# A change to a kernel

A Trainium2 kernel in Tile for eight cores. Each change is traced through the code before it is run; then its result is given, and at the end why.

## The reference

~~~python
import numpy as np
import jax
import jax.numpy as jnp
def _softmax(x, axis=-1):
    return jax.nn.softmax(x, axis=axis)
def _gelu(x):
    return jax.nn.gelu(x, approximate=True)
def _silu(x):
    return jax.nn.silu(x)
def _sigmoid(x):
    return jax.nn.sigmoid(x)
def _layernorm(x, axis=-1, eps=1e-5):
    m = jnp.mean(x, axis=axis, keepdims=True)
    v = jnp.var(x, axis=axis, keepdims=True)
    return (x - m) / jnp.sqrt(v + eps)
def _scatter_add(tgt, idx, src, axis=0):
    return tgt.at[idx].add(src)
def _segment_sum(src, seg, n):
    return jax.ops.segment_sum(src, seg, n)
kernel_name = 'mk_conv_preact_d1_conv_nchw128_9bf02f'
def setup_float32(seed: int = 0):
    np.random.seed(seed)
    _w = jnp.asarray
    def _rec_inputs():
        import jax
        import jax.numpy as jnp
        _gk = jax.random.key(0)
        x = -0.000296 + 1 * jax.random.normal(jax.random.fold_in(_gk, 1), (160, 128, 32, 32), jnp.float32)
        return x
    x = _rec_inputs()
    def _L0_conv_setup():
        import jax, jax.numpy as jnp
        import numpy as np
        N = 5
        IN_CH = 128
        OUT_CH = 128
        K = 3
        STRIDE = 1
        PAD = 1
        RES_DENOS = (3.0, 5.0)
        def _ste_floor(v):
            return v + jax.lax.stop_gradient(jnp.floor(v) - v)
        key = jax.random.key(0)
        kx, ku = jax.random.split(key)
        D = IN_CH * OUT_CH * K * K
        x = jax.random.normal(kx, (160, IN_CH, 32, 32), dtype=jnp.float32)
        U = jax.random.normal(ku, (N, D), dtype=jnp.float32) * jnp.sqrt(2.0 / D).astype(jnp.float32)
        return {'x': x, 'U': U}
    _L0_conv_all = _L0_conv_setup()
    _L0_conv_in = {k: v for k, v in _L0_conv_all.items() if k in ('U', )}
    del _L0_conv_all
    return {
        "x": x,
        "L0_conv_U": _L0_conv_in["U"],
    }
def reference_float32(x, L0_conv_U):
    import jax
    import jax.numpy as jnp
    def _L0_conv_ref(x, U):
        import jax, jax.numpy as jnp
        import numpy as np
        N = 5
        IN_CH = 128
        OUT_CH = 128
        K = 3
        STRIDE = 1
        PAD = 1
        RES_DENOS = (3.0, 5.0)
        def _ste_floor(v):
            return v + jax.lax.stop_gradient(jnp.floor(v) - v)
        beta = jnp.max(U)
        alpha = jnp.min(U)
        s1 = (beta - alpha) / RES_DENOS[0]
        v1 = s1 * _ste_floor(U / s1)
        s2 = s1 / RES_DENOS[1]
        v2 = s2 * _ste_floor((U - v1) / s2)
        w = (v1 + v2).reshape(OUT_CH * N, IN_CH, K, K)
        B, C, H, W = x.shape
        xb = x.reshape(B // N, N * C, H, W)
        act = jax.lax.conv_general_dilated(xb, w, window_strides=(STRIDE, STRIDE), padding=[(PAD, PAD), (PAD, PAD)], dimension_numbers=('NCHW', 'OIHW', 'NCHW'), feature_group_count=N)
        b2, c2, h2, w2 = act.shape
        return act.reshape(b2 * N, c2 // N, h2, w2)
    def _gn(v, G=32, eps=1e-5):
        B_, C_, H_, W_ = v.shape
        g = v.reshape(B_, G, C_ // G, H_, W_)
        m = jnp.mean(g, axis=(2, 3, 4), keepdims=True)
        s = jnp.var(g, axis=(2, 3, 4), keepdims=True)
        return ((g - m) / jnp.sqrt(s + eps)).reshape(v.shape)
    def _ln_c(v, eps=1e-6):
        m = jnp.mean(v, axis=1, keepdims=True)
        s = jnp.var(v, axis=1, keepdims=True)
        return (v - m) / jnp.sqrt(s + eps)
    def _ln_t(v, eps=1e-5):
        m = jnp.mean(v, axis=-1, keepdims=True)
        s = jnp.var(v, axis=-1, keepdims=True)
        return (v - m) / jnp.sqrt(s + eps)
    def _to_tokens(v):
        B_, C_, H_, W_ = v.shape
        return v.reshape(B_, C_, H_ * W_).transpose(0, 2, 1)
    def _from_tokens(t, like):
        B_, C_, H_, W_ = like.shape
        return t.transpose(0, 2, 1).reshape(B_, C_, H_, W_)
    x = x + _L0_conv_ref(_gn(x), L0_conv_U)
    return x
def setup_inputs():
    return {k: jnp.asarray(v).astype(jnp.bfloat16) for k, v in setup_float32(0).items()}
def reference(**inputs):
    out = reference_float32(**{k: v.astype(jnp.float32) for k, v in inputs.items()})
    return jax.tree.map(lambda v: v.astype(jnp.bfloat16), out)
~~~

## The kernel

This version passes the check below.

~~~python
import concourse.bass as bass
import concourse.tile as tile
from concourse import mybir
from concourse.libnrt import get_dma_mask_from_physical, logical_to_physical_core_id, PhysicalAddress
from concourse.masks import make_identity
BF = mybir.dt.bfloat16
F32 = mybir.dt.float32
ET = mybir.EngineType
ALU = mybir.AluOpType
ACTF = mybir.ActivationFunctionType
AX = mybir.AxisListType
N_ARMS = 256
COUNTS = (4, 4, 5, 5, 5)
SLOTS = 4
MAGIC = 1.5 * 2.0**23
AHEAD = 6
def input_shard_spec():
    return {}
POS = [(s, p) for s in range(5) for p in range(COUNTS[s])]
FIRST = [sum(COUNTS[:s]) for s in range(5)]
N_POS = len(POS)
def image_of(rank, j):
    s, p = POS[j]
    shared = 7 * COUNTS[s]
    q = shared + p if rank == 0 else 7 * p + rank - 1
    if q >= 32:
        return None
    return 5 * q + s
OWN = sum(image_of(0, j) is not None for j in range(N_POS))
MSGS = [([j], h, 2 * j + h) for j in range(3) for h in range(2)] + [([3], None, 6)]
for _j in range(4, N_POS, 2):
    MSGS.append(([j for j in (_j, _j + 1) if j < N_POS], None, (0, 1, 7, 8)[_j // 2 % 4]))
N_SEM = 9
DIES = (range(1, 4), range(4, 8))
def kernel(tc, ins, outs):
    nc = tc.nc
    x_d = ins["x"].rearrange("b c h w -> c b (h w)")
    u_d = ins["L0_conv_U"].rearrange("n (o k) -> n o k", o=128)
    u_flat = ins["L0_conv_U"].rearrange("n k -> (n k)")
    out_d = outs[0].rearrange("b c h w -> c b (h w)")
    share = 5 * 128 * 1152 // 8
    with (
        tc.sbuf_pool(name="keep", bufs=1) as keep,
        tc.sbuf_pool(name="work", bufs=3) as work,
        tc.psum_pool(name="ps_t", bufs=3) as ps_t,
        tc.psum_pool(name="ps_c", bufs=4) as ps_c,
        tc.psum_pool(name="ps_s", bufs=1) as ps_s,
        tc.manual_schedule(engines={ET.PE, ET.Activation, ET.DVE, ET.SP, ET.Pool}),
    ):
        recv = keep.tile([128, 7, SLOTS * 2048], BF, name="recv")
        every = keep.tile([2, 8, 1], F32, name="every")
        xt = [keep.tile([128, 2048], BF, name=f"x_{i}") for i in range((N_POS + 1) // 2)]
        def part(t, j, h=None):
            at = 1024 * (j % 2)
            return t[:, at : at + 1024] if h is None else t[:, at + 512 * h : at + 512 * h + 512]
        def xs(j, h=None):
            return part(xt[j // 2], j, h)
        ut = [keep.tile([128, 1152], BF, name=f"u_{s}") for s in range(5)]
        wt = [keep.tile([128, 9, 128], BF, name=f"w_{s}") for s in range(5)]
        xp = [keep.tile([128, 34, 34], BF, name=f"xp_{i}") for i in range(4)]
        piece = keep.tile([128, share // 128], BF, name="piece")
        with tc.collective(
            replica_groups=[list(range(8))],
            shared_outs=[recv[:], every[:]],
            sems=7 * N_SEM + 3,
        ) as cc:
            arrived = lambda r, m: cc.sems[(r - 1) * N_SEM + MSGS[m][2]]
            ack = cc.sems[7 * N_SEM : 7 * N_SEM + 2]
            every_sem = cc.sems[7 * N_SEM + 2]
            def load(items, ranged=False):
                for arm in tc.SwitchCoreId([ET.SP], n=N_ARMS):
                    r = arm.logical % 8
                    if ranged:
                        mine = u_flat[r * share : (r + 1) * share].rearrange("(p f) -> p f", p=128)
                        nc.sync.dma_start(out=piece[:], in_=mine)
                    for it in items:
                        if isinstance(it, tuple):
                            if r:
                                nc.sync.dma_start(out=ut[it[1]][:], in_=u_d[it[1]])
                        elif image_of(r, it) is not None:
                            nc.sync.dma_start(out=xs(it), in_=x_d[:, image_of(r, it), :])
            def gate(it):
                dst = ut[it[1]] if isinstance(it, tuple) else xs(it)
                nc.vector.memset(dst[:, :2], 0.0)
            load([0], ranged=True)
            nc.sync.dma_start(out=ut[0][:], in_=u_d[0])
            load([1])
            nc.sync.dma_start(out=ut[1][:], in_=u_d[1])
            warm = keep.tile([128, 512], BF, name="warm")
            nc.vector.memset(warm[:], 0.0)
            ones2 = keep.tile([2, 128], BF, name="ones2")
            nc.vector.memset(ones2[:], 1.0)
            half = keep.tile([128, 1], F32, name="half")
            nc.vector.memset(half[:], -0.5 + 2.0**-20)
            eps = keep.tile([128, 1], F32, name="eps")
            nc.vector.memset(eps[:], 1e-5)
            gmask = keep.tile([128, 128], F32, name="gmask")
            nc.vector.memset(gmask[:], 0.25)
            for t in xp:
                nc.vector.memset(t[:, 0:34:33, :], 0.0)
                nc.vector.memset(t[:, :, 0:34:33], 0.0)
            ident = keep.tile([128, 128], BF, name="ident")
            make_identity(nc, ident[:])
            ident15 = keep.tile([128, 128], BF, name="ident15")
            nc.vector.tensor_scalar(out=ident15[:], in0=ident[:], scalar1=15.0, scalar2=None, op0=ALU.mult)
            g3 = gmask[:].rearrange("p (g k) -> p g k", k=4)
            nc.gpsimd.affine_select(
                out=g3, in_=g3, pattern=[[-4, 32], [0, 4]], compare_op=ALU.is_ge,
                fill=0.0, base=0, channel_multiplier=1,
            )
            nc.gpsimd.affine_select(
                out=g3, in_=g3, pattern=[[4, 32], [0, 4]], compare_op=ALU.is_ge,
                fill=0.0, base=3, channel_multiplier=-1,
            )
            gmask8 = keep.tile([128, 128], F32, name="gmask8")
            nc.gpsimd.tensor_scalar(out=gmask8[:], in0=gmask[:], scalar1=0.5, scalar2=0.0, op0=ALU.mult, op1=ALU.add)
            for s in range(2, 5):
                nc.gpsimd.memset(ut[s][:].bitcast(F32), 0.0)
            root = keep.tile([128, 1], F32, name="root")
            nc.scalar.activation(out=root[:], in_=eps[:], func=ACTF.Sqrt)
            def warm_up(n):
                for _ in range(n):
                    pd = ps_c.tile([128, 512], F32, name="ps")
                    nc.tensor.matmul(pd[:], lhsT=warm[:, :128], rhs=warm[:], start=True, stop=True)
            u3 = [u[:].rearrange("p (i t) -> p i t", t=9) for u in ut]
            turned, scaled = {}, {}
            def w_turn(s, c):
                pw = ps_t.tile([128, 3, 128], F32, name="pw")
                for t in range(3):
                    nc.tensor.matmul(pw[:, t, :], lhsT=u3[s][:, :, 3 * c + t], rhs=ident15[:], start=True, stop=True)
                turned[s, c] = pw
            def w_scale(s, a, b, on_dve=False):
                tf = work.tile([128, b - a, 128], F32, name="tf")
                src = turned[s, a // 3][:, a % 3 : a % 3 + b - a, :]
                if on_dve:
                    nc.vector.tensor_scalar(
                        out=tf[:], in0=src, scalar1=inv[:], scalar2=half[:], op0=ALU.mult, op1=ALU.add
                    )
                else:
                    nc.scalar.activation(out=tf[:], in_=src, func=ACTF.Identity, bias=half[:], scale=inv[:])
                scaled[s, a] = tf
            def w_round(s, a, b):
                tf = scaled.pop((s, a))
                nc.vector.tensor_scalar(
                    out=wt[s][:, a:b, :], in0=tf[:], scalar1=MAGIC, scalar2=-MAGIC, op0=ALU.add, op1=ALU.add
                )
            def bn(j, mv, i):
                st = work.tile([128, 2, 6], F32, name="st")
                for h in range(2):
                    nc.vector.bn_stats(out=st[:, h, :], in_=xs(j, h))
                nc.vector.bn_aggr(out=mv[:, i, :], in_=st[:])
                nc.vector.scalar_tensor_tensor(
                    out=mv[:, i, 1:2], in0=mv[:, i, 0:1], scalar=mv[:, i, 0:1], in1=mv[:, i, 1:2],
                    op0=ALU.mult, op1=ALU.add,
                )
            def spread(mv, n):
                pg = ps_s.tile([128, n, 2], F32, name="pt")
                nc.tensor.matmul(pg[:], lhsT=gmask[:], rhs=mv[:], start=True, stop=True)
                return pg
            junk = keep.tile([128, 1024], BF, name="junk")
            def sums(src, mv, i):
                n = src.shape[1]
                for k, func, scale in ((0, ACTF.Identity, 1.0 / 1024), (1, ACTF.Square, 1.0 / 32)):
                    nc.scalar.activation(
                        out=junk[:, :n], in_=src, func=func, scale=scale, accum_out=mv[:, i, k : k + 1]
                    )
            def deviation(pg, n):
                gm = work.tile([128, n, 2], F32, name="gm")
                nc.vector.tensor_copy(out=gm[:], in_=pg[:])
                var = work.tile([128, n], F32, name="var")
                for i in range(n):
                    nc.vector.scalar_tensor_tensor(
                        out=var[:, i : i + 1], in0=gm[:, i, 0:1], scalar=gm[:, i, 0:1], in1=gm[:, i, 1:2],
                        op0=ALU.mult, op1=ALU.subtract,
                    )
                nc.vector.tensor_scalar(
                    out=var[:], in0=var[:], scalar1=0.0, scalar2=-1.0, op0=ALU.min, op1=ALU.mult
                )
                std = work.tile([128, n], F32, name="std")
                nc.scalar.activation(out=std[:], in_=var[:], func=ACTF.Sqrt, bias=eps[:])
                return gm, std
            def scale_bias(gm, std, n):
                rstd = work.tile([128, n], F32, name="rstd")
                nc.vector.reciprocal(out=rstd[:], in_=std[:])
                nb = work.tile([128, n], F32, name="nb")
                nc.vector.scalar_tensor_tensor(
                    out=nb[:], in0=gm[:, :, 0], scalar=-1.0, in1=rstd[:], op0=ALU.mult, op1=ALU.mult
                )
                return [(rstd[:, i : i + 1], nb[:, i : i + 1]) for i in range(n)]
            def normalise(j, ab):
                nc.scalar.activation(
                    out=xp[j % len(xp)][:, 1:33, 1:33], in_=xs(j).rearrange("p (h w) -> p h w", w=32),
                    func=ACTF.Identity, bias=ab[1], scale=ab[0],
                )
            warm_up(8)
            mm = keep.tile([128, 2], BF, name="mm")
            folds = []
            for i, op in enumerate((ALU.max, ALU.min)):
                fold = keep.tile([128, 360], BF, name=f"fold_{i}")
                nc.vector.tensor_tensor(out=fold[:], in0=piece[:, :360], in1=piece[:, 360:], op=op)
                folds.append(fold)
            for i, op in enumerate((ALU.max, ALU.min)):
                nc.vector.tensor_reduce(out=mm[:, i : i + 1], in_=folds[i][:], axis=AX.X, op=op, negate=i == 1)
            pt = ps_c.tile([2, 128], F32, name="ps")
            nc.tensor.matmul(pt[:], lhsT=mm[:], rhs=ident[:], start=True, stop=True)
            rm = keep.tile([2, 1], F32, name="rm")
            nc.vector.tensor_reduce(out=rm[:], in_=pt[:], axis=AX.X, op=ALU.max)
            cc.remote_dma_broadcast_einops(every[:], rm[:], remote_sem=every_sem, repeat="R p f -> S p R f")
            cc.wait_inc(every_sem, 16, acquire=[every[:]])
            for j in range(N_POS):
                if any(image_of(r, j) is None for r in range(8)):
                    nc.gpsimd.memset(xs(j).bitcast(F32), 0.0)
            gate(2)
            load(range(2, OWN))
            half0 = keep.tile([128, 1, 2], F32, name="half0")
            sums(xs(0, 0), half0, 0)
            mv1 = keep.tile([128, 1, 2], F32, name="mv1")
            nc.scalar.activation(
                out=junk[:], in_=xs(1), func=ACTF.Identity, scale=1.0 / 1024, accum_out=mv1[:, 0, 0:1]
            )
            st0 = keep.tile([128, 6], F32, name="st0")
            nc.vector.bn_stats(out=st0[:], in_=xs(0, 1))
            mv0 = keep.tile([128, 1, 2], F32, name="mv0")
            nc.vector.bn_aggr(out=mv0[:, 0, :], in_=st0[:])
            nc.vector.scalar_tensor_tensor(
                out=mv0[:, 0, 1:2], in0=mv0[:, 0, 0:1], scalar=mv0[:, 0, 0:1], in1=mv0[:, 0, 1:2],
                op0=ALU.mult, op1=ALU.add,
            )
            for c in range(3):
                w_turn(0, c)
            pg = ps_s.tile([128, 1, 2], F32, name="pt")
            nc.tensor.matmul(pg[:], lhsT=gmask[:], rhs=half0[:], start=True, stop=False)
            nc.tensor.matmul(pg[:], lhsT=gmask8[:], rhs=mv0[:], start=False, stop=True)
            warm_up(3)
            mean0 = keep.tile([128, 1], F32, name="mean0")
            nc.vector.tensor_copy(out=mean0[:], in_=pg[:, 0, 0:1])
            var0 = keep.tile([128, 1], F32, name="var0")
            nc.vector.scalar_tensor_tensor(
                out=var0[:], in0=mean0[:], scalar=mean0[:], in1=pg[:, 0, 1:2], op0=ALU.mult, op1=ALU.subtract,
            )
            nc.vector.tensor_scalar(out=var0[:], in0=var0[:], scalar1=0.0, scalar2=-1.0, op0=ALU.min, op1=ALU.mult)
            std0 = keep.tile([128, 1], F32, name="std0")
            nc.scalar.activation(out=std0[:], in_=var0[:], func=ACTF.Sqrt, bias=eps[:])
            nc.scalar.activation(
                out=junk[:], in_=xs(1), func=ACTF.Square, scale=1.0 / 32, accum_out=mv1[:, 0, 1:2]
            )
            rstd0 = keep.tile([128, 1], F32, name="rstd0")
            nc.vector.reciprocal(out=rstd0[:], in_=std0[:])
            nc.vector.tensor_scalar(
                out=xp[0][:, 1:18, 1:33], in0=xs(0)[:, : 17 * 32].rearrange("p (h w) -> p h w", w=32),
                scalar1=mean0[:], scalar2=rstd0[:], op0=ALU.subtract, op1=ALU.mult,
            )
            top = keep.tile([2, 1], BF, name="top")
            nc.vector.tensor_reduce(out=top[:], in_=every[:].rearrange("p r f -> p (r f)"), axis=AX.X, op=ALU.max)
            pr = ps_c.tile([128, 1], F32, name="ps")
            nc.tensor.matmul(pr[:], lhsT=ones2[:], rhs=top[:], start=True, stop=True)
            warm_up(3)
            inv = keep.tile([128, 1], F32, name="inv")
            nc.vector.reciprocal(out=inv[:], in_=pr[:])
            w_scale(0, 0, 3, on_dve=True)
            w_scale(0, 3, 6)
            w_round(0, 0, 3)
            nb0 = keep.tile([128, 1], F32, name="nb0")
            nc.vector.scalar_tensor_tensor(
                out=nb0[:], in0=mean0[:], scalar=-1.0, in1=rstd0[:], op0=ALU.mult, op1=ALU.mult
            )
            w_scale(0, 6, 9)
            w_round(0, 3, 6)
            nc.scalar.activation(
                out=xp[0][:, 18:33, 1:33], in_=xs(0)[:, 17 * 32 :].rearrange("p (h w) -> p h w", w=32),
                func=ACTF.Identity, bias=nb0[:], scale=rstd0[:],
            )
            w_round(0, 6, 9)
            s2 = keep.tile([128, 1], F32, name="s2")
            nc.vector.tensor_scalar(out=s2[:], in0=pr[:], scalar1=1.0 / 15.0, scalar2=None, op0=ALU.mult)
            norm = {}
            before = [[] for _ in range(2 * N_POS)]
            amid = [[] for _ in range(2 * N_POS)]
            box = {}
            def at(where, k, f, *a, **kw):
                where[k].append(lambda: f(*a, **kw))
            def measure(js):
                mv = box[js[0]] = work.tile([128, len(js), 2], F32, name="mv")
                bn(js[0], mv, 0)
                if len(js) > 1:
                    sums(xs(js[1]), mv, 1)
            def finish(js):
                box[js[0]] = deviation(spread(box[js[0]], len(js)), len(js))
            def settle(js):
                for j, ab in zip(js, scale_bias(*box[js[0]], len(js))):
                    norm[j] = ab
            def norm_late(j):
                normalise(j, norm[j])
            box[1] = mv1
            finish([1])
            at(before, 1, settle, [1])
            at(before, 1, norm_late, 1)
            for j in range(2, N_POS, 2):
                js = [i for i in (j, j + 1) if i < N_POS]
                k = max(1, 2 * j - 4)
                at(before, k, measure, js)
                at(amid, k + 1, finish, js)
                at(before, k + 2, settle, js)
                at(before, k + 2, norm_late, j)
                if len(js) > 1:
                    at(before, k + 3, norm_late, j + 1)
            for s in range(1, 5):
                for c in range(3):
                    k = 2 * FIRST[s] - 6 + c
                    at(before, k, w_turn, s, c)
                    at(before, k, w_scale, s, 3 * c, 3 * c + 3)
                    at(before, k + 1, w_round, s, 3 * c, 3 * c + 3)
            early, late = [("u", 2), 8, 9, 10, 11, 12], [13, ("u", 3), 14, 15, 16, 17, 18, ("u", 4), 19, 20, 21, 22]
            for i, it in enumerate(early):
                at(before, 1 + i, gate, it)
            at(before, 8, load, early)
            for i, it in enumerate(late):
                at(before, 8 + i, gate, it)
            at(before, 19, load, late)
            for j in range(N_POS):
                s, _ = POS[j]
                pad = xp[j % len(xp)]
                for h in range(2):
                    for f in before[2 * j + h]:
                        f()
                    ps = ps_c.tile([128, 512], F32, name="ps")
                    for t in range(9):
                        if t == 5:
                            for f in amid[2 * j + h]:
                                f()
                        dy, dx = divmod(t, 3)
                        nc.tensor.matmul(
                            ps[:].rearrange("p (h w) -> p h w", w=32), lhsT=wt[s][:, t, :],
                            rhs=pad[:, 16 * h + dy : 16 * h + dy + 16, dx : dx + 32],
                            start=t == 0, stop=t == 8,
                        )
                    nc.vector.scalar_tensor_tensor(
                        out=xs(j, h), in0=ps[:], scalar=s2[:], in1=xs(j, h), op0=ALU.mult, op1=ALU.add
                    )
            def held(r, m):
                return [j for j in MSGS[m][0] if image_of(r, j) is not None]
            def columns(js, h, base=0):
                at = base + 1024 * (js[0] % 2)
                if h is not None:
                    return slice(at + 512 * h, at + 512 * h + 512)
                return slice(at, at + 1024 * len(js))
            def slot(js):
                return js[0] // 2 % SLOTS * 2048
            def bank(j):
                return j // 4
            for arm in tc.SwitchCoreId([ET.Pool, ET.SP], n=N_ARMS):
                me = arm.logical % 8
                chip = arm.logical - me
                phys = lambda rank: PhysicalAddress.from_phys(
                    logical_to_physical_core_id(chip + rank, arm.node_id_4), node_id=arm.node_id_4
                )
                if me:
                    to = phys(0)
                    mask = get_dma_mask_from_physical(arm.pa.phys, to.phys)
                    owned = 1
                    for m, (_, h, _) in enumerate(MSGS):
                        js = held(me, m)
                        if not js:
                            continue
                        if bank(js[0]) > owned:
                            owned = bank(js[0])
                            cc.wait_inc(ack[owned % 2], 1, block_collective=True)
                        cc.remote_dma(
                            recv[:, me - 1, columns(js, h, slot(js))], xt[js[0] // 2][:, columns(js, h)],
                            remote_sem=arrived(me, m), pid=to.pnc, routing_id=to.rid, dma_engine_mask=mask,
                        )
                else:
                    cc.wait_entry_barrier(synchronizes=[recv[:]])
                    def wait_for(r, m):
                        js, h = held(r, m), MSGS[m][1]
                        mask = get_dma_mask_from_physical(phys(r).phys, arm.pa.phys)
                        cc.wait_inc(
                            arrived(r, m), mask.bit_count(), acquire=[recv[:, r - 1, columns(js, h, slot(js))]]
                        )
                    def give_back(r, m):
                        done = bank(MSGS[m][0][0])
                        if m + 1 < len(MSGS) and bank(MSGS[m + 1][0][0]) == done:
                            return
                        if not any(bank(j) == done + 2 and image_of(r, j) is not None for j in range(N_POS)):
                            return
                        back = get_dma_mask_from_physical(arm.pa.phys, phys(r).phys)
                        at = done % 2 * 4096
                        cc.remote_sem_update(
                            ack[done % 2], pid=phys(r).pnc, routing_id=phys(r).rid,
                            dma_engine_mask=back & -back, release=[recv[:, r - 1, at : at + 4096]],
                        )
                    for m, (places, h, _) in enumerate(MSGS):
                        for j in held(0, m):
                            rows = slice(0, 1024) if h is None else slice(512 * h, 512 * h + 512)
                            nc.sync.dma_start(out=out_d[:, image_of(0, j), rows], in_=xs(j, h))
                        if len(places) == 1 and places[0] < 4:
                            j = places[0]
                            rows = slice(0, 1024) if h is None else slice(512 * h, 512 * h + 512)
                            for rs in DIES:
                                for r in rs:
                                    wait_for(r, m)
                                bs = [image_of(r, j) for r in rs]
                                nc.sync.dma_start(
                                    out=out_d[:, bs[0] : bs[-1] + 1 : 5, rows],
                                    in_=recv[:, rs[0] - 1 : rs[-1], columns([j], h, slot([j]))],
                                )
                                for r in rs:
                                    give_back(r, m)
                            continue
                        for r in range(1, 8):
                            js = held(r, m)
                            if not js:
                                continue
                            wait_for(r, m)
                            bs = [image_of(r, j) for j in js]
                            src = recv[:, r - 1, columns(js, h, slot(js))]
                            if len(bs) == 2 and bs[1] > bs[0]:
                                nc.sync.dma_start(
                                    out=out_d[:, bs[0] : bs[1] + 1 : bs[1] - bs[0], :],
                                    in_=src.rearrange("p (k n) -> p k n", k=2),
                                )
                            else:
                                for i, b in enumerate(bs):
                                    nc.sync.dma_start(out=out_d[:, b, :], in_=src[:, 1024 * i : 1024 * i + 1024])
                            give_back(r, m)
~~~

## The check

Each version is built for the chip and then run in the instruction-level simulator with its race detector on. The run must end, and the outputs must be finite and agree with the reference within bounds. A version can fail by a data race, a semaphore race, a deadlock, NaN or inf, wrong values, a read of memory that it has not written, or a refusal by the build. The simulator fills memory that was never written with NaN and refuses most reads of bytes that still belong to an earlier tile. Tile gives a tile its slot at its first write; tiles of one tag take their slots in the order in which the code first writes them, while other ready work may be reordered; a deadlock over slots is found when the kernel is built.

## Change 1, to the kernel above

~~~diff
--- before.py
+++ after.py
@@ -27,10 +27,10 @@
         return None
     return 5 * q + s
 OWN = sum(image_of(0, j) is not None for j in range(N_POS))
-MSGS = [([j], h, 2 * j + h) for j in range(3) for h in range(2)] + [([3], None, 6)]
-for _j in range(4, N_POS, 2):
+MSGS = [([j], h, 2 * j + h) for j in range(3) for h in range(2)] + [([j], None, 3 + j) for j in range(3, 8)]
+for _j in range(8, N_POS, 2):
     MSGS.append(([j for j in (_j, _j + 1) if j < N_POS], None, (0, 1, 7, 8)[_j // 2 % 4]))
-N_SEM = 9
+N_SEM = 11
 DIES = (range(1, 4), range(4, 8))
 def kernel(tc, ins, outs):
     nc = tc.nc
@@ -212,26 +212,34 @@
                     nc.gpsimd.memset(xs(j).bitcast(F32), 0.0)
             gate(2)
             load(range(2, OWN))
-            half0 = keep.tile([128, 1, 2], F32, name="half0")
-            sums(xs(0, 0), half0, 0)
-            mv1 = keep.tile([128, 1, 2], F32, name="mv1")
-            nc.scalar.activation(
-                out=junk[:], in_=xs(1), func=ACTF.Identity, scale=1.0 / 1024, accum_out=mv1[:, 0, 0:1]
-            )
-            st0 = keep.tile([128, 6], F32, name="st0")
-            nc.vector.bn_stats(out=st0[:], in_=xs(0, 1))
-            mv0 = keep.tile([128, 1, 2], F32, name="mv0")
-            nc.vector.bn_aggr(out=mv0[:, 0, :], in_=st0[:])
-            nc.vector.scalar_tensor_tensor(
-                out=mv0[:, 0, 1:2], in0=mv0[:, 0, 0:1], scalar=mv0[:, 0, 0:1], in1=mv0[:, 0, 1:2],
-                op0=ALU.mult, op1=ALU.add,
-            )
+            def bn_half(j, h):
+                st = keep.tile([128, 6], F32, name=f"st{j}")
+                nc.vector.bn_stats(out=st[:], in_=xs(j, h))
+                return st
+            def bn_moments(st, j):
+                mv = keep.tile([128, 1, 2], F32, name=f"mv{j}")
+                nc.vector.bn_aggr(out=mv[:, 0, :], in_=st[:])
+                nc.vector.scalar_tensor_tensor(
+                    out=mv[:, 0, 1:2], in0=mv[:, 0, 0:1], scalar=mv[:, 0, 0:1], in1=mv[:, 0, 1:2],
+                    op0=ALU.mult, op1=ALU.add,
+                )
+                return mv
+            def spread_halves(act, dve):
+                pg = ps_s.tile([128, 1, 2], F32, name="pt")
+                nc.tensor.matmul(pg[:], lhsT=gmask[:], rhs=act[:], start=True, stop=False)
+                nc.tensor.matmul(pg[:], lhsT=gmask8[:], rhs=dve[:], start=False, stop=True)
+                return pg
+            act0 = keep.tile([128, 1, 2], F32, name="act0")
+            sums(xs(0, 0), act0, 0)
+            act1 = keep.tile([128, 1, 2], F32, name="act1")
+            sums(xs(1, 1), act1, 0)
+            dve0 = bn_moments(bn_half(0, 1), 0)
+            st1 = bn_half(1, 0)
             for c in range(3):
                 w_turn(0, c)
-            pg = ps_s.tile([128, 1, 2], F32, name="pt")
-            nc.tensor.matmul(pg[:], lhsT=gmask[:], rhs=half0[:], start=True, stop=False)
-            nc.tensor.matmul(pg[:], lhsT=gmask8[:], rhs=mv0[:], start=False, stop=True)
-            warm_up(3)
+            warm_up(2)
+            pg = spread_halves(act0, dve0)
+            warm_up(4)
             mean0 = keep.tile([128, 1], F32, name="mean0")
             nc.vector.tensor_copy(out=mean0[:], in_=pg[:, 0, 0:1])
             var0 = keep.tile([128, 1], F32, name="var0")
@@ -241,42 +249,43 @@
             nc.vector.tensor_scalar(out=var0[:], in0=var0[:], scalar1=0.0, scalar2=-1.0, op0=ALU.min, op1=ALU.mult)
             std0 = keep.tile([128, 1], F32, name="std0")
             nc.scalar.activation(out=std0[:], in_=var0[:], func=ACTF.Sqrt, bias=eps[:])
-            nc.scalar.activation(
-                out=junk[:], in_=xs(1), func=ACTF.Square, scale=1.0 / 32, accum_out=mv1[:, 0, 1:2]
-            )
-            rstd0 = keep.tile([128, 1], F32, name="rstd0")
-            nc.vector.reciprocal(out=rstd0[:], in_=std0[:])
-            nc.vector.tensor_scalar(
-                out=xp[0][:, 1:18, 1:33], in0=xs(0)[:, : 17 * 32].rearrange("p (h w) -> p h w", w=32),
-                scalar1=mean0[:], scalar2=rstd0[:], op0=ALU.subtract, op1=ALU.mult,
-            )
             top = keep.tile([2, 1], BF, name="top")
             nc.vector.tensor_reduce(out=top[:], in_=every[:].rearrange("p r f -> p (r f)"), axis=AX.X, op=ALU.max)
             pr = ps_c.tile([128, 1], F32, name="ps")
             nc.tensor.matmul(pr[:], lhsT=ones2[:], rhs=top[:], start=True, stop=True)
+            dve1 = bn_moments(st1, 1)
+            pg1 = spread_halves(act1, dve1)
             warm_up(3)
+            rstd0 = keep.tile([128, 1], F32, name="rstd0")
+            nc.vector.reciprocal(out=rstd0[:], in_=std0[:])
             inv = keep.tile([128, 1], F32, name="inv")
             nc.vector.reciprocal(out=inv[:], in_=pr[:])
-            w_scale(0, 0, 3, on_dve=True)
-            w_scale(0, 3, 6)
-            w_round(0, 0, 3)
+            w_scale(0, 0, 1)
+            nc.vector.tensor_scalar(
+                out=xp[0][:, 1:18, 1:33], in0=xs(0)[:, : 17 * 32].rearrange("p (h w) -> p h w", w=32),
+                scalar1=mean0[:], scalar2=rstd0[:], op0=ALU.subtract, op1=ALU.mult,
+            )
+            w_scale(0, 1, 3)
+            w_round(0, 0, 1)
             nb0 = keep.tile([128, 1], F32, name="nb0")
             nc.vector.scalar_tensor_tensor(
                 out=nb0[:], in0=mean0[:], scalar=-1.0, in1=rstd0[:], op0=ALU.mult, op1=ALU.mult
             )
+            w_scale(0, 3, 6)
+            w_round(0, 1, 3)
             w_scale(0, 6, 9)
+            s2 = keep.tile([128, 1], F32, name="s2")
+            nc.vector.tensor_scalar(out=s2[:], in0=pr[:], scalar1=1.0 / 15.0, scalar2=None, op0=ALU.mult)
             w_round(0, 3, 6)
             nc.scalar.activation(
                 out=xp[0][:, 18:33, 1:33], in_=xs(0)[:, 17 * 32 :].rearrange("p (h w) -> p h w", w=32),
                 func=ACTF.Identity, bias=nb0[:], scale=rstd0[:],
             )
+            box = {1: deviation(pg1, 1)}
             w_round(0, 6, 9)
-            s2 = keep.tile([128, 1], F32, name="s2")
-            nc.vector.tensor_scalar(out=s2[:], in0=pr[:], scalar1=1.0 / 15.0, scalar2=None, op0=ALU.mult)
             norm = {}
             before = [[] for _ in range(2 * N_POS)]
             amid = [[] for _ in range(2 * N_POS)]
-            box = {}
             def at(where, k, f, *a, **kw):
                 where[k].append(lambda: f(*a, **kw))
             def measure(js):
@@ -291,19 +300,25 @@
                     norm[j] = ab
             def norm_late(j):
                 normalise(j, norm[j])
-            box[1] = mv1
-            finish([1])
+            def measure_act(j):
+                box[j] = work.tile([128, 1, 2], F32, name="mv")
+                sums(xs(j), box[j], 0)
             at(before, 1, settle, [1])
             at(before, 1, norm_late, 1)
-            for j in range(2, N_POS, 2):
+            at(before, 1, measure, [2])
+            at(before, 1, measure_act, 3)
+            for j in (2, 3):
+                at(amid, j, finish, [j])
+                at(before, j + 1, settle, [j])
+                at(before, j + 1, norm_late, j)
+            for j in range(4, N_POS, 2):
                 js = [i for i in (j, j + 1) if i < N_POS]
-                k = max(1, 2 * j - 4)
-                at(before, k, measure, js)
-                at(amid, k + 1, finish, js)
-                at(before, k + 2, settle, js)
-                at(before, k + 2, norm_late, j)
+                at(before, 2 * j - 5, measure, js)
+                at(amid, 2 * j - 3, finish, js)
+                at(before, 2 * j - 2, settle, js)
+                at(before, 2 * j - 2, norm_late, j)
                 if len(js) > 1:
-                    at(before, k + 3, norm_late, j + 1)
+                    at(before, 2 * j - 1, norm_late, j + 1)
             for s in range(1, 5):
                 for c in range(3):
                     k = 2 * FIRST[s] - 6 + c
@@ -393,7 +408,7 @@
                         for j in held(0, m):
                             rows = slice(0, 1024) if h is None else slice(512 * h, 512 * h + 512)
                             nc.sync.dma_start(out=out_d[:, image_of(0, j), rows], in_=xs(j, h))
-                        if len(places) == 1 and places[0] < 4:
+                        if len(places) == 1 and places[0] < 8:
                             j = places[0]
                             rows = slice(0, 1024) if h is None else slice(512 * h, 512 * h + 512)
                             for rs in DIES:
~~~

### Trace

1. Hunks in the order of the diff.
 - `MSGS`, `N_SEM`: places 3 to 7 become single messages on indices 6 to 10, and pairs start at 8. `cc.sems` grows from 66 to 80.
 - Prologue statistics: `half0` and the ACT/DVE split for place 1 become helpers `bn_half`, `bn_moments`, `spread_halves`. Keep tiles are `act0, act1, st0, st1, mv0, mv1`. The `pt` bank of `ps_s` is filled twice.
 - Prologue order: `rstd0`, the first part of `xp[0]`, `w_scale(0, 0, 1)`, `w_scale(0, 1, 3)`, `s2`, and `box = {1: deviation(pg1, 1)}`. Tags `tf`, `gm`, `var`, `std`, and PSUM tags `ps`, `pw`.
 - Schedule: `measure_act`, places 2 and 3 handled singly, and pairs from 4 with `measure` at `2 * j - 5`.
 - Receiver: the per-die path now covers `places[0] < 8`.

2. Semaphores by hand. Indices after the change: m0 to m5 use 0..5, places 3..7 use 6..10, (8,9) 0, (10,11) 1, (12,13) 7, (14,15) 8, (16,17) 0, (18,19) 1, (20,21) 7, (22) 8. The largest address is 6*11+10 = 76, `ack` is 77..78, and `every_sem` is 79. That fits 80, below the 256 per core that the Trainium skill's overview gives.
 Can place 4 and (12,13) meet on index 7? (12,13) lies in bank 3, so its sender first runs `cc.wait_inc(ack[owned % 2], 1, ...)` on `ack[1]`. That is raised after the last message of bank 1, place 7, where `bank(MSGS[m + 1][0][0])` is 2. The receiver has by then waited for place 4. Index 8, place 5 against (14,15), closes the same way. Index 0, m0 against (8,9), needs `ack[0]` from bank 0, raised after place 3.

3. Receive columns. Place 4: slot 2 gives 4096..5119. Place 5: 5120..6143. Places 6 and 7: 6144..8191. Bank 1's release starts at 1*4096 and covers these.
 In the die path, does each rank hold places 4 to 7? s = 1, p = 0..3, q = 7p+r-1 is at most 27, so yes. `bs` steps by 5 and the source is `[128, 3 or 4, 1024]`, matching `rows = slice(0, 1024)`. Every rank gets `give_back` after place 7. No wait cycle: bank 2 needs only bank 0's return, and senders and receiver both go in message order.

4. Prologue values. `sums(xs(1, 1), act1, 0)` gives half-image contributions (scales 1/1024 and 1/32), weighted by `gmask` = 0.25. `st1` gives the mean and second moment of the other half, weighted by `gmask8` = 0.125. The sum is the group mean and the mean square. All six statistic tiles are written before they are read. `start=True, stop=False`, then `start=False` to the same bank is one accumulation group.

5. PSUM slots. `pg` occupies the only `pt` slot. Must `pg1` wait on a reader that comes later? Its readers `mean0` and `var0` precede `bn_moments(st1, 1)` on DVE, and PE reaches `pg1` after them, so no cycle arises. `deviation(pg1, 1)` reads `pg1` before `finish([2])` needs the slot.
 In `ps_c`, `pr` and three warm-ups fill four slots. The warm-ups have no readers, and `pr` is last read by `s2`, emitted before the convolutions. `pw` has three tiles for three slots, and the first w_turn of s=1 is at `before[2]`, after all w_scale of s=0.

6. `tf`: scales at 0, 1, 3 and 6 are the four first writes. The fourth reuses the first slot, released by `w_round(0, 0, 1)`, which DVE reaches before anything that needs the fourth. Slices: a=1 gives `turned[0, 0][:, 1:3]`, and the keys (0,0), (0,1), (0,3), (0,6) each get one pop. ACT reading PSUM and writing SBUF is legal.

7. Space, in bytes per partition: recv 114688, xt 49152, ut and wt 23040, xp 9248, piece 1440, tf 4608, warm 1024, the two idents 512, masks 1024, junk 2048, folds 1440. That is 208224. Small keep tiles take about 418 (ones2 256, every 32, the rest 130), and the other work tags 336. The total is 208978 against about 208 KiB. The diff itself adds only two small tiles, 32 bytes before padding. No refusal appears here.

8. Schedule, first trips. `before[1]`: settle 1, normalise 1, measure 2 by DVE, measure 3 by ACT. Places 2 and 3 were loaded by `load(range(2, OWN))`, OWN = 8. `amid[2]` and `amid[3]` finish them, and normalisation is at `before[3]` and `before[4]`, before convolutions at k = 4 and 6. Pair (4,5): measure at 3, finish at amid 5, settle at 6. At most two `mv` tiles are live, within three slots. `xp[0]` is rewritten for place 4 at `before[6]`, after its reads at k = 0, 1.

9. Measuring has moved one step earlier for pairs. Does each measure still follow its load? `load(early)` runs at `before[8]` with places 8 to 12; measures of (8,9) and (10,11) are at 11 and 15, after it. `load(late)` runs at `before[19]` with 13 to 22. Pair (12,13): 2*12-5 = 19, the same list. Pair (14,15): 23, and the final trip (22): 39, both after.
 Order inside `before[19]` is append order. `at(before, 2 * j - 5, measure, js)` is appended in the loop, and `at(before, 19, load, late)` further down. So `measure([12, 13])` is emitted before the load of 13. Formerly it was at 2*12-4 = 20, after the load.

10. What does that measure read? Place 12 was loaded early. Place 13 is read by `sums(xs(js[1]), mv, 1)`. Are those bytes unwritten? For rank 0, `image_of(0, 13)` has q = 35, so None, and the memset loop runs `nc.gpsimd.memset(xs(j).bitcast(F32), 0.0)` on place 13 on every core. The gate at `before[8]` also writes zeros into two columns. The read is therefore of written zeros, neither NaN nor a foreign tile.
 Could the load land first, or race? Tile orders accesses as traced: the ACT read precedes the DMA write, so the DMA waits for the read. The zeros are read on every schedule.

11. Consequence for place 13. The mean square and mean are 0, `var` is zero, `std` is sqrt(1e-5), and `rstd` is about 316 instead of about 1. `norm_late(13)` at `before[23]` runs after the load and normalises real x with scale 316 and bias 0. The convolution term has a spread near 0.0037*sqrt(1152), about 0.13; it becomes about 40. All values stay finite in bf16.
 Ranks 1 to 7 each own q = r-1 at place 13, images 5(r-1)+3, so seven images (3, 8, ..., 33) come out wrong. Rank 0 holds no image there.

12. Remaining places: w_turn for s = 3 starts at 2*13-6 = 20, after `("u", 3)` is loaded at 19; s = 4 starts at 30. Both are unchanged.

13. Weighing: the semaphores, slots, PSUM banks and space close. The one fault is certain on every schedule: statistics of place 13 are taken from the zero fill ahead of its load in `before[19]`. The forecast is a run that ends with finite outputs, seven images of which are far from the reference.

Verdict before the run: it gives wrong values (chance of passing: 3 in 100).

### Result

The version gave wrong values.

~~~text
AssertionError: relative error 8.532301e+00 > 2e-2
assert 8.532301212914309 < 0.02
~~~

## Trying a fix

Steps 9 to 11 found it: seven of 160 images off by a spread near 40 give roughly 40 * sqrt(7/160) = 8.4, matching 8.532301 against 0.02. Place 13 must be loaded before `before[19]`; putting it in `early` keeps the new measure position and every gate ahead of its load.

~~~diff
--- before.py
+++ after.py
@@ -326,5 +326,5 @@
                     at(before, k, w_scale, s, 3 * c, 3 * c + 3)
                     at(before, k + 1, w_round, s, 3 * c, 3 * c + 3)
-            early, late = [("u", 2), 8, 9, 10, 11, 12], [13, ("u", 3), 14, 15, 16, 17, 18, ("u", 4), 19, 20, 21, 22]
+            early, late = [("u", 2), 8, 9, 10, 11, 12, 13], [("u", 3), 14, 15, 16, 17, 18, ("u", 4), 19, 20, 21, 22]
             for i, it in enumerate(early):
                 at(before, 1 + i, gate, it)
~~~

The gate of place 13 moves to `before[7]` and its load to `before[8]`, eleven trips ahead of the measure. The late gates fill 8 to 18, still before the load at 19. The measure of (14,15) at 23 and the `w_turn` of s = 3 at 20 still follow that load. No tile or semaphore is added, and the size of the error leaves little room for a second wrong value. A pass is expected. Chance of passing: 94 in 100.

The patched version passed the check.

The pass confirms that the order inside `before[19]` was the fault; no chip ran the patched version. The patch cures it and keeps the earlier measure. It gives up only the late issue of place 13's load, now with `early`, and puts every late gate one trip sooner. Place 13 need not be loaded in a list before `before[19]`, as the try says; its load need only precede the measure, so appending the late gates and load above the pair loop would also serve, untested. Reading 8.532301 as a norm ratio is only likely, since the message does not define it.

## Why change 1 failed

A per-step list runs in append order, because `for f in before[2 * j + h]:` walks it as filled, and Tile keeps the traced order of a read and a later write. Before change 1 the pair (12, 13) was measured at 2*12-4 = 20, one list after the late load, so append order within a list did not matter for that pair. A chip would compute the same wrong statistics, since the order is in the program (not run).

The trace in hindsight. The forecast was right. Steps 9 to 11 decided it. Step 1 is false in a detail: "places 3 to 7 become single messages"; place 3 was already `([3], None, 6)`, so only 4 to 7 become single. Its "ACT/DVE split for place 1" is loose too: before the change that split served place 0, and place 1 was measured on ACT alone; the change gives place 1 a split. Its prologue order is off as well: `w_scale(0, 0, 1)` stands before the first part of `xp[0]`, not after it, which changes no result. The recounted numbers hold: 80 semaphores with `every_sem` at 79, measures at 11, 15, 19, 23 and 39, and `w_turn` for s = 3 at 20. The failing run agrees that the early read was legal and finite. The semaphore and slot closures are supported by the patched version, which leaves those lines alone and passes.

To carry over. When a change moves a measuring step earlier in per-step work lists, recompute its index against the load of every tile it reads, and on a tie compare append order; a zero fill there turns a missing load into finite wrong statistics.
